# A change to a kernel

A Trainium2 kernel in Tile. Each change is traced through the code before it is run; then its result is given, and at the end why.

## The inputs

From the reference program:

~~~python
kernel_name = 'mk_adj_seq_d2_adj_512_3ed22e'
def setup_inputs(seed: int = 0):
    np.random.seed(seed)
    _w = jnp.asarray
    def _rec_inputs():
        import jax
        import jax.numpy as jnp
        _gk = jax.random.key(seed)
        x = 7.22e-05 + 1 * jax.random.normal(jax.random.fold_in(_gk, 1), (64, 256, 512), jnp.float32)
        _a = jax.random.bernoulli(jax.random.fold_in(_gk, 2), 0.03125, (64, 256, 256))
        _a = jnp.logical_or(_a, jnp.swapaxes(_a, -1, -2))
        _a = jnp.logical_or(_a, jnp.eye(256, dtype=bool))
        _af = _a.astype(jnp.float32)
        adj = _af
        return x, adj
    x, adj = _rec_inputs()
    def _L0_gnn_setup():
        import jax, jax.numpy as jnp
        import numpy as np
        BS, N, H = (8, 2048, 512)
        NEG_INF = -1000000000.0
        LEAKY_SLOPE = 0.01
        key = jax.random.key(seed)
        ks = jax.random.split(key, 8)
        feats = jax.random.normal(ks[0], (BS, N, H), dtype=jnp.float32)
        adj = jax.random.randint(ks[1], (BS, N, N), 0, 2).astype(jnp.float32)
        adj = jnp.maximum(adj, jnp.eye(N, dtype=jnp.float32)[None])
        s = 1.0 / np.sqrt(H)
        return {'feats': feats, 'adj_mat': adj, 'fc_w': jax.random.normal(ks[2], (H, H), dtype=jnp.float32) * s, 'fc_b': jax.random.normal(ks[3], (H,), dtype=jnp.float32) * s, 'q_w': jax.random.normal(ks[4], (1, H), dtype=jnp.float32) * s, 'q_b': jax.random.normal(ks[5], (1,), dtype=jnp.float32) * s, 'k_w': jax.random.normal(ks[6], (1, H), dtype=jnp.float32) * s, 'k_b': jax.random.normal(ks[7], (1,), dtype=jnp.float32) * s}
    _L0_gnn_all = _L0_gnn_setup()
    _L0_gnn_in = {k: v for k, v in _L0_gnn_all.items() if k in ('fc_w', 'fc_b', 'q_w', 'q_b', 'k_w', 'k_b', )}
    del _L0_gnn_all
    def _L1_gnn_setup():
        import jax, jax.numpy as jnp
        import numpy as np
        NUM_HEADS = 8
        EPS = 1e-09
        key = jax.random.key(seed)
        ks = jax.random.split(key, 8)
        B, N, D = (2, 2048, 512)
        s = 1.0 / np.sqrt(D)
        x = jax.random.normal(ks[0], (B, N, D), dtype=jnp.float32)
        adjacency = jax.random.uniform(ks[1], (B, N, N), dtype=jnp.float32)
        W_q = jax.random.normal(ks[2], (D, D), dtype=jnp.float32) * s
        W_k = jax.random.normal(ks[3], (D, D), dtype=jnp.float32) * s
        W_v = jax.random.normal(ks[4], (D, D), dtype=jnp.float32) * s
        b_q = jnp.zeros((D,), jnp.float32)
        b_k = jnp.zeros((D,), jnp.float32)
        b_v = jnp.zeros((D,), jnp.float32)
        w_g = jax.random.normal(ks[5], (2 * D,), dtype=jnp.float32) * (1.0 / np.sqrt(2 * D))
        b_g = jnp.zeros((), jnp.float32)
        return {'x': x, 'adjacency': adjacency, 'W_q': W_q, 'b_q': b_q, 'W_k': W_k, 'b_k': b_k, 'W_v': W_v, 'b_v': b_v, 'w_g': w_g, 'b_g': b_g}
    _L1_gnn_all = _L1_gnn_setup()
    _L1_gnn_in = {k: v for k, v in _L1_gnn_all.items() if k in ('W_q', 'b_q', 'W_k', 'b_k', 'W_v', 'b_v', 'w_g', 'b_g', )}
    del _L1_gnn_all
    return {
        "x": x,
        "adj": adj,
        "L0_gnn_fc_w": _L0_gnn_in["fc_w"],
        "L0_gnn_fc_b": _L0_gnn_in["fc_b"],
        "L0_gnn_q_w": _L0_gnn_in["q_w"],
        "L0_gnn_q_b": _L0_gnn_in["q_b"],
        "L0_gnn_k_w": _L0_gnn_in["k_w"],
        "L0_gnn_k_b": _L0_gnn_in["k_b"],
        "L1_gnn_W_q": _L1_gnn_in["W_q"],
        "L1_gnn_b_q": _L1_gnn_in["b_q"],
        "L1_gnn_W_k": _L1_gnn_in["W_k"],
        "L1_gnn_b_k": _L1_gnn_in["b_k"],
        "L1_gnn_W_v": _L1_gnn_in["W_v"],
        "L1_gnn_b_v": _L1_gnn_in["b_v"],
        "L1_gnn_w_g": _L1_gnn_in["w_g"],
        "L1_gnn_b_g": _L1_gnn_in["b_g"],
    }
~~~

## The kernel

This version passes the check below.

~~~python
from contextlib import ExitStack
import concourse.bass as bass
import concourse.tile as tile
from concourse import act_sets
from concourse import mybir
from concourse.bass import ts
from concourse.masks import make_identity
from concourse._compat import with_exitstack
F32 = mybir.dt.float32
I32 = mybir.dt.int32
AF = mybir.ActivationFunctionType
ALU = mybir.AluOpType
AX = mybir.AxisListType
ENGINES = {getattr(mybir.EngineType, e) for e in ("PE", "DVE", "Activation", "Pool", "SP")}
P = 128
LOWEST = -3.4028234663852886e38
R_LOW, R_HIGH = 1e-20, 1e25
@with_exitstack
def kernel_body(
    ctx: ExitStack,
    tc: tile.TileContext,
    x: bass.AP,
    adj: bass.AP,
    fc_w: bass.AP,
    fc_b: bass.AP,
    q_w: bass.AP,
    q_b: bass.AP,
    k_w: bass.AP,
    k_b: bass.AP,
    W_q: bass.AP,
    b_q: bass.AP,
    W_k: bass.AP,
    b_k: bass.AP,
    W_v: bass.AP,
    b_v: bass.AP,
    w_g: bass.AP,
    b_g: bass.AP,
    out: bass.AP,
):
    nc = tc.nc
    NB, N, D = x.shape
    NH = 8
    HD = D // NH
    B = 32
    RS = P // 4
    NC = D // P
    TPG = N // P
    GP = 2
    T = GP * TPG
    TOK = GP * N
    NG = NB // GP
    SCALE = 1.0 / HD**0.5
    HALF = D // 2
    xf = x.rearrange("b n d -> (b n) d")
    af = adj.rearrange("b n m -> (b n) m")
    of = out.rearrange("b n d -> (b n) d")
    const = ctx.enter_context(tc.tile_pool(name="const", bufs=1))
    both = [i for i, a in enumerate(act_sets.SETS) if a.name == "natural_log_exp_and_others"]
    nc.scalar.add_instruction(
        mybir.InstLoadActFuncSet(
            name=nc.get_next_instruction_name(), act_func_set_id=both[0], ins=[], outs=[]
        )
    )
    ident = const.tile([P, P], F32, tag="ident", name="ident")
    make_identity(nc, ident)
    eps = const.tile([P, 1], F32, tag="eps", name="eps")
    nc.gpsimd.memset(eps, 1e-9)
    def column(src, tag, pool=const, q=nc.sync):
        t = pool.tile([P, NC], F32, tag=tag, name=tag)
        q.dma_start(t, src.rearrange("(c p) -> p c", p=P))
        return t
    def row(src, tag, pool=const):
        n = src.shape[0]
        t = pool.tile([P, n], F32, tag=tag, name=tag)
        nc.sync.dma_start(t, src.unsqueeze(0).to_broadcast([P, n]))
        return t
    def weights(src, tag, pool):
        t = pool.tile([P, NC, D], F32, tag=tag, name=tag)
        nc.sync.dma_start(t, src.rearrange("(c p) d -> p c d", p=P))
        return t
    def transposed_weights(w, pool, psum, copy):
        t = pool.tile([P, NC, D], F32, tag="fcT", name="fcT")
        for hc in range(NC):
            pt = psum.tile([P, 512], F32, tag="bank", name=f"pfc_{hc}")
            for oc in range(NC):
                nc.tensor.transpose(pt[:, ts(oc, P)], w[:, oc, ts(hc, P)], ident)
            copy(t[:, hc, :], pt)
        return t
    wk_row = const.tile([P, D], F32, tag="wk_row", name="wk_row")
    wq_row = const.tile([P, D], F32, tag="wq_row", name="wq_row")
    kqc = const.tile([P, 1], F32, tag="kqc", name="kqc")
    recip0 = const.tile([P, NG, T], F32, tag="recip0", name="recip0")
    recip1 = const.tile([P, NG, GP, 2, N // B], F32, tag="recip1", name="recip1")
    def fast():
        main = ExitStack()
        with main:
            one = main.enter_context(tc.tile_pool(name="one", bufs=1))
            wts = main.enter_context(tc.tile_pool(name="wts", bufs=1))
            two = main.enter_context(tc.tile_pool(name="two", bufs=2))
            four = main.enter_context(tc.tile_pool(name="four", bufs=4))
            six = main.enter_context(tc.tile_pool(name="six", bufs=6))
            ps = main.enter_context(
                tc.tile_pool(name="ps", bufs=4, space=bass.MemoryType.PSUM)
            )
            psc = main.enter_context(
                tc.tile_pool(name="psc", bufs=2, space=bass.MemoryType.PSUM)
            )
            def bank(name):
                return ps.tile([P, 512], F32, tag="bank", name=name)
            def pair(name):
                return psc.tile([P, 2, 512], F32, tag="pair", name=name)
            dram = main.enter_context(
                tc.tile_pool(name="dram", bufs=2, space=bass.MemoryType.DRAM)
            )
            def load_adj(g):
                a_sb = one.tile([P, TPG, GP * N // B, B], F32, tag="adj", name=f"adj_{g}")
                src = af[ts(g, TOK), :].rearrange(
                    "(b r) (j q c) -> q r j b c", r=B, q=P // B, c=B
                )
                for q in range(P // B):
                    nc.sync.dma_start(a_sb[q * B : (q + 1) * B], src[q])
                return a_sb
            def load_x(g):
                x_sb = one.tile([P, T, D], F32, tag="x", name=f"x_{g}")
                nc.sync.dma_start(x_sb, xf[ts(g, TOK), :].rearrange("(t p) d -> p t d", p=P))
                return x_sb
            ones = const.tile([P, 2, RS], F32, tag="ones", name="ones")
            nc.gpsimd.memset(ones, 0.0)
            for n in range(2):
                nc.gpsimd.memset(ones[:, n, n : n + 1], 1.0)
            fc_nat = one.tile([P, T, D], F32, tag="xT", name="fc_nat")
            nc.scalar.dma_start(fc_nat, fc_w.rearrange("(c p) h -> p c h", p=P))
            qw_col = column(q_w.rearrange("a h -> (a h)"), "qw_col")
            kw_col = column(k_w.rearrange("a h -> (a h)"), "kw_col")
            fcb_col = column(fc_b, "fcb_col")
            qb = row(q_b, "qb")
            kb = row(k_b, "kb")
            x_0, adj_0 = load_x(0), load_adj(0)
            wq_sb = weights(W_q, "wq", wts)
            wk_sb = weights(W_k, "wk", wts)
            wv_sb = weights(W_v, "wv", wts)
            bq_col = column(b_q, "bq_col")
            bk_col = column(b_k, "bk_col")
            wgc_row = row(w_g[D : 2 * D], "wgc_row")
            bv_col = column(b_v, "bv_col")
            def row_of_x(col, dst, name):
                pw = bank(name)
                for oc in range(NC):
                    nc.tensor.matmul(
                        pw, lhsT=col[:, oc : oc + 1].to_broadcast([P, P]), rhs=fc_nat[:, oc, :],
                        start=(oc == 0), stop=(oc == NC - 1),
                    )
                nc.scalar.copy(dst, pw)
            def constant():
                pk = bank("pk")
                for n, col in enumerate((qw_col, kw_col)):
                    for oc in range(NC):
                        nc.tensor.matmul(
                            pk[:, 0:1], lhsT=col[:, oc : oc + 1].to_broadcast([P, P]),
                            rhs=fcb_col[:, oc : oc + 1],
                            start=(n == 0 and oc == 0), stop=(n == 1 and oc == NC - 1),
                        )
                nc.vector.scalar_tensor_tensor(kqc, pk[:, 0:1], qb, kb, ALU.add, ALU.add)
            def block(w, r, c):
                return w[:, 2 * r : 2 * r + 2, c * HALF : (c + 1) * HALF]
            def blocks_of_weights(w, name):
                a11, a12, a21, a22 = (block(w, f, o) for o, f in ((0, 0), (0, 1), (1, 0), (1, 1)))
                s = wts.tile([P, 3, 2, HALF], F32, tag=f"{name}_s", name=f"{name}_s")
                nc.vector.tensor_tensor(s[:, 1], a11, a21, ALU.subtract)
                nc.vector.tensor_tensor(a21, a21, a22, ALU.add)
                nc.vector.tensor_tensor(s[:, 0], a21, a11, ALU.subtract)
                nc.vector.tensor_tensor(s[:, 2], a12, s[:, 0], ALU.subtract)
                return {1: a11, 2: a12, 3: s[:, 2], 4: a22, 5: a21, 6: s[:, 0], 7: s[:, 1]}
            def blocks_of_tokens(xT, name):
                b11, b12, b21, b22 = (block(xT, f, k) for f, k in ((0, 0), (0, 1), (1, 0), (1, 1)))
                s = one.tile([P, 4, 2, N], F32, tag="tb", name=name)
                sums = ((b12, b11), (b22, s[:, 0]), (b22, b12), (b21, s[:, 1]))
                def issue(n):
                    nc.vector.tensor_tensor(s[:, n], *sums[n], ALU.subtract)
                return {1: b11, 2: b21, 3: b22, 4: s[:, 3], 5: s[:, 0], 6: s[:, 1], 7: s[:, 2]}, issue
            class Product:
                def __init__(self, name, a, b, out, rows, bias=None):
                    self.name, self.a, self.b, self.out = name, a, b, out
                    self.rows, self.bias = rows, bias
                def add(self, n, dst, start):
                    l, r = (self.b[n], self.a[n]) if self.rows else (self.a[n], self.b[n])
                    for m in range(2):
                        for k in range(2):
                            nc.tensor.matmul(
                                dst[:, m, :], lhsT=l[:, k, ts(m, P)], rhs=r[:, k, :],
                                start=(start and m == 0 and k == 0), stop=(m == 1 and k == 1),
                                skip_group_check=True,
                            )
                def fresh(self, n):
                    dst = bank(f"{self.name}_{n}").rearrange("p (m k) -> p m k", m=2)
                    self.add(n, dst, True)
                    return dst
                def read(self, dst, src, o):
                    if self.bias is None:
                        nc.scalar.copy(dst, src)
                        return
                    for m in range(2):
                        nc.scalar.activation(
                            dst[:, m], src[:, m], AF.Identity,
                            bias=self.bias[:, 2 * o + m : 2 * o + m + 1],
                        )
                def keep(self, src, o, n):
                    s = four.tile([P, 2, HALF], F32, tag="s", name=f"{self.name}_s{n}")
                    self.read(s, src, o)
                    return s
                def sum(self, o, k, src, s):
                    nc.vector.tensor_tensor(self.out(o, k), src, s, ALU.add)
                def p1(self):
                    self.r = self.fresh(1)
                def keep_1(self):
                    self.s1 = self.keep(self.r, 0, 1)
                def p2(self):
                    self.r1 = self.fresh(2)
                def sum_00(self):
                    self.sum(0, 0, self.r1, self.s1)
                def p6(self):
                    self.add(6, self.r, False)
                    self.s2 = self.keep(self.r, 1, 2)
                def p7(self):
                    self.r2 = self.fresh(7)
                def p5(self):
                    self.add(5, self.r, False)
                    self.s4 = self.keep(self.r, 1, 4)
                def sum_11(self):
                    self.sum(1, 1, self.r2, self.s4)
                def p3(self):
                    self.add(3, self.r, False)
                    self.read(self.out(0, 1), self.r, 0)
                def p4(self):
                    self.add(4, self.r2, False)
                def sum_10(self):
                    self.sum(1, 0, self.r2, self.s2)
            class Mixed(Product):
                def __init__(self, name, a, b, out, to, r):
                    super().__init__(name, a, b, out, True)
                    self.to, self.recip = to, r
                def keep(self, src, o, n):
                    k = n // 4
                    s = four.tile([P, 2, HALF], F32, tag="s", name=f"{self.name}_s{n}")
                    for m in range(2):
                        nc.scalar.mul(s[:, m], src[:, m], self.recip[:, TPG * k + m : TPG * k + m + 1])
                    nc.gpsimd.tensor_tensor(s, s, self.out(o, k), ALU.add)
                    return s
                def sum(self, o, k, src, s):
                    dst = self.to(o, k)
                    for m in range(2):
                        nc.vector.scalar_tensor_tensor(
                            dst[:, m], src[:, m], self.recip[:, TPG * k + m : TPG * k + m + 1],
                            s[:, m], ALU.mult, ALU.add,
                        )
                def p3(self):
                    self.add(3, self.r, False)
                def sum_01(self):
                    self.sum(0, 1, self.r, self.out(0, 1))
            def dot_rows(src, w_row, init, dst, name):
                junk = one.tile([P, D], F32, tag="junk", name=name)
                nc.vector.tensor_tensor_reduce(
                    out=junk, in0=src, in1=w_row, scale=1.0, scalar=init,
                    op0=ALU.mult, op1=ALU.add, accum_out=dst,
                )
            class Group:
                def __init__(self, g):
                    self.g = g
                    self.kq = two.tile([P, 2, T], F32, tag="kq", name=f"kq_{g}")
                def load_adj(self):
                    self.a = load_adj(self.g)
                def load_x(self):
                    self.x = load_x(self.g)
                def dot_k(self, t):
                    dot_rows(
                        self.x[:, t, :], wk_row, kqc, self.kq[:, 0, t : t + 1], f"jk_{self.g}_{t}"
                    )
                def dot_q(self, t):
                    dot_rows(
                        self.x[:, t, :], wq_row, 0.0, self.kq[:, 1, t : t + 1], f"jq_{self.g}_{t}"
                    )
                def adjt(self):
                    g = self.g
                    self.am = two.tile([P, TPG, GP, N], F32, tag="am", name=f"am_{g}")
                    self.e0 = one.tile([P, TPG, GP, N], F32, tag="e0", name=f"e0_{g}")
                    flat = "p j g i -> p (j g i)"
                    am, e0 = self.am.rearrange(flat), self.e0.rearrange(flat)
                    nc.vector.transpose(am, self.a.rearrange("p j b c -> p (j b c)"))
                    nc.vector.tensor_scalar(e0, am, 1.0, 1e9, ALU.subtract, ALU.mult)
                def add_eps(self):
                    am = self.am.rearrange("p j g i -> p (j g i)")
                    nc.scalar.activation(am, am, AF.Identity, bias=eps)
                def queries(self):
                    pt = bank(f"qrow_{self.g}")
                    for t in range(T):
                        nc.tensor.transpose(
                            pt[:, ts(t, P)], self.kq[:, 1, t : t + 1].to_broadcast([P, P]),
                            ident,
                        )
                    self.qrow = one.tile([P, P, T], F32, tag="qrow", name=f"qrow_{self.g}")
                    nc.scalar.copy(self.qrow.rearrange("p n t -> p t n"), pt.rearrange("p (t n) -> p t n", t=T))
                def spread(self):
                    q = dram.tile([TOK], F32, tag="q", name=f"q_{self.g}")
                    nc.sync.dma_start(q.rearrange("(p t) -> p t", p=P), self.kq[:, 1, :])
                    self.qrow = one.tile([P, P, T], F32, tag="qrow", name=f"qrow_{self.g}")
                    nc.sync.dma_start(
                        self.qrow.rearrange("p n t -> p (n t)"),
                        q.unsqueeze(0).to_broadcast([P, TOK]),
                    )
                def weights(self, jc):
                    e = self.e0[:, jc].rearrange("p g i -> p (g i)")
                    for gr in range(GP):
                        t = gr * TPG + jc
                        eg = self.e0[:, jc, gr].rearrange("p (t n) -> p t n", t=TPG)
                        nc.vector.scalar_tensor_tensor(
                            eg, self.qrow[:, :, ts(gr, TPG)].rearrange("p n t -> p t n"),
                            self.kq[:, 0, t : t + 1], eg, ALU.add, ALU.add,
                        )
                    nc.vector.scalar_tensor_tensor(e, e, 0.01, e, ALU.mult, ALU.max)
                    nc.scalar.activation(e, e, AF.Exp)
                def sums(self):
                    sm = bank(f"sm0_{self.g}")[:, 0:P]
                    for jc in range(TPG):
                        for t in range(T):
                            gr, ic = divmod(t, TPG)
                            nc.tensor.matmul(
                                sm[ts(t, RS), :], lhsT=ones[:, 0, :], rhs=self.e0[:, jc, gr, ts(ic, P)],
                                start=(jc == 0), stop=(jc == TPG - 1), tile_position=(0, t * RS),
                            )
                    self.sms = one.tile([P, P], F32, tag="sms", name=f"sms_{self.g}")
                    nc.scalar.copy(self.sms, sm)
                def recip(self):
                    pt = bank(f"rc_{self.g}")[:, 0:P]
                    nc.tensor.transpose(pt, self.sms, ident)
                    nc.vector.reciprocal(
                        recip0[:, self.g, :], pt.rearrange("p (t r) -> p t r", t=T)[:, :, 0]
                    )
                def mix(self, c):
                    g = self.g
                    if c == 0:
                        def of_tokens(src):
                            return lambda o, k: src[
                                :, TPG * k : TPG * (k + 1), o * HALF : (o + 1) * HALF
                            ]
                        self.yT = one.tile([P, NC, TOK], F32, tag="xT", name=f"yT_{g}")
                        self.x1 = one.tile([P, T, D], F32, tag="x1", name=f"x1_{g}")
                        b, self.ysum = blocks_of_tokens(self.yT, f"tb_{g}")
                        self.pf = Mixed(
                            f"pf_{g}", a_w["fc"], b, of_tokens(self.x), of_tokens(self.x1), recip0[:, g, :]
                        )
                    y = bank(f"y_{g}_{c}")
                    for gr in range(GP):
                        for j in range(TPG):
                            nc.tensor.matmul(
                                y[:, ts(gr, N)], lhsT=self.x[:, gr * TPG + j, ts(c, P)],
                                rhs=self.e0[:, j, gr, :],
                                start=(gr == 0 and j == 0), stop=(gr == GP - 1 and j == TPG - 1),
                                skip_group_check=True,
                            )
                    nc.scalar.copy(self.yT[:, c, :], y)
                def x1t(self, t):
                    g = self.g
                    if not hasattr(self, "x1T"):
                        def to(dst):
                            return lambda o, k: block(dst, o, k)
                        def to_v(o, k):
                            return self.v[:, TPG * k : TPG * (k + 1), o * HALF : (o + 1) * HALF]
                        self.x1T = one.tile([P, NC, TOK], F32, tag="xT", name=f"x1T_{g}")
                        self.c = two.tile([P, T], F32, tag="c", name=f"c_{g}")
                        self.qT = one.tile([P, NC, TOK], F32, tag="qT", name=f"qT_{g}")
                        self.kT = one.tile([P, NC, TOK], F32, tag="kT", name=f"kT_{g}")
                        self.v = one.tile([P, T, D], F32, tag="v", name=f"v_{g}")
                        b, self.xsum = blocks_of_tokens(self.x1T, f"t1b_{g}")
                        self.pv = Product(f"pv_{g}", a_w["v"], b, to_v, True)
                        self.pq = Product(f"pq_{g}", a_w["q"], b, to(self.qT), False, bq_col)
                        self.pk = Product(f"pk_{g}", a_w["k"], b, to(self.kT), False, bk_col)
                    pt = bank(f"x1Tp_{g}_{t}")
                    for c in range(NC):
                        nc.tensor.transpose(pt[:, ts(c, P)], self.x1[:, t, ts(c, P)], ident)
                    for c in range(NC):
                        nc.scalar.activation(
                            self.x1T[:, c, ts(t, P)], pt[:, ts(c, P)], AF.Identity,
                            bias=fcb_col[:, c : c + 1],
                        )
                def keys(self, t):
                    dot_rows(
                        self.x1[:, t, :], wgc_row, 0.0, self.c[:, t : t + 1], f"jc_{self.g}_{t}"
                    )
                def residual(self, gr):
                    self.xv = one.tile([P, NC, N], F32, tag="oTs", name=f"xv_{self.g}_{gr}")
                    for c in range(NC):
                        nc.scalar.activation(
                            self.xv[:, c], self.x1T[:, c, ts(gr, N)], AF.Identity,
                            bias=bv_col[:, c : c + 1],
                        )
                def turn_residual(self, gr):
                    if gr == 0:
                        self.xb = {}
                    self.xb[gr] = two.tile([P, NC * N], F32, tag="xb", name=f"xb_{self.g}_{gr}")
                    nc.vector.transpose(self.xb[gr], self.xv.rearrange("p c i -> p (c i)"))
                def scores(self, u):
                    g, (gr, hg) = self.g, divmod(u, 2)
                    if u == 0:
                        self.e, self.esum, self.oTs, self.sms1 = {}, {}, {}, {}
                    for jc in range(TPG):
                        t = gr * TPG + jc
                        sc = pair(f"sc_{g}_{u}_{jc}").rearrange("p a (b i) -> p a b i", b=2)
                        for pr in range(2):
                            for par in range(2):
                                rows = slice(par * HD, (par + 1) * HD)
                                nc.tensor.matmul(
                                    sc[:, par, pr, :],
                                    lhsT=self.kT[rows, 2 * hg + pr, ts(t, P)],
                                    rhs=self.qT[rows, 2 * hg + pr, ts(gr, N)],
                                    start=True,
                                    stop=True,
                                )
                        e = six.tile([P, 2, 2, N], F32, tag="e", name=f"e_{g}_{u}_{jc}")
                        nc.scalar.activation(e, sc, AF.Exp, bias=self.c[:, t : t + 1], scale=SCALE)
                        self.e[u, jc] = e
                def factor(self, u, jc):
                    ef = self.e[u, jc].rearrange("p a b i -> p (a b) i")
                    nc.vector.tensor_tensor(
                        ef, ef,
                        self.am[:, jc, u // 2, :].unsqueeze(1).to_broadcast([P, 4, N]), ALU.mult,
                    )
                def both(self, u):
                    self.esum[u] = two.tile([P, 2, 2, N], F32, tag="es", name=f"es_{self.g}_{u}")
                    nc.vector.tensor_tensor(self.esum[u], self.e[u, 0], self.e[u, 1], ALU.add)
                def attend(self, gr):
                    g = self.g
                    self.oTs[gr] = one.tile([P, 2, 512], F32, tag="oTs", name=f"oTs_{g}_{gr}")
                    for hg in range(2):
                        po = bank(f"oT_{g}_{gr}_{hg}")
                        oT = po.rearrange("p (r i) -> p r i", r=2)
                        for pr in range(2):
                            for jc in range(TPG):
                                for par in range(2):
                                    h = 4 * hg + 2 * pr + par
                                    nc.tensor.matmul(
                                        oT[par * HD : (par + 1) * HD, pr, :],
                                        lhsT=self.v[:, gr * TPG + jc, ts(h, HD)],
                                        rhs=self.e[2 * gr + hg, jc][:, par, pr, :],
                                        start=(jc == 0),
                                        stop=(jc == TPG - 1),
                                    )
                        nc.scalar.copy(self.oTs[gr][:, hg, :], po)
                    sm = bank(f"sm_{g}_{gr}")[:, 0:N]
                    for hg in range(2):
                        for n in range(4):
                            nc.tensor.matmul(
                                sm[ts(n, RS), :], lhsT=ones[:, hg, :],
                                rhs=self.esum[2 * gr + hg][:, n // 2, n % 2, :],
                                start=(hg == 0), stop=(hg == 1), tile_position=(0, n * RS),
                                skip_group_check=True,
                            )
                    self.sms1[gr] = one.tile([P, N], F32, tag="sms1", name=f"sms1_{g}_{gr}")
                    nc.scalar.copy(self.sms1[gr], sm)
                def turn(self, gr):
                    g = self.g
                    self.osb = two.tile([P, NC * N], F32, tag="osb", name=f"osb_{g}_{gr}")
                    nc.vector.transpose(self.osb, self.oTs[gr].rearrange("p a i -> p (a i)"))
                    self.st = one.tile([P, N], F32, tag="st", name=f"st_{g}_{gr}")
                    nc.vector.transpose(self.st, self.sms1[gr])
                def divide(self, gr):
                    g, nb = self.g, N // B
                    rc = recip1[:, g, gr]
                    nc.vector.reciprocal(rc, self.st.rearrange("p (b c) -> p c b", c=B)[:, 0:2, :])
                    rs = two.tile([P, 2, 2, nb], F32, tag="rs", name=f"rs_{g}_{gr}")
                    nc.vector.tensor_copy(rs, rc.unsqueeze(2).to_broadcast([P, 2, 2, nb]))
                    for q in range(4):
                        m = q ^ 1
                        nc.vector.tensor_copy(
                            rs[q * B : (q + 1) * B, :, m % 2, :], rc[m * B : (m + 1) * B]
                        )
                    blocks = self.osb.rearrange("p (m c) -> p m c", c=B)
                    nc.vector.tensor_tensor(
                        blocks, blocks,
                        rs.rearrange("p a n b -> p (a n b)").unsqueeze(2).to_broadcast(
                            [P, NC * nb, B]
                        ), ALU.mult,
                    )
                def complete(self, gr):
                    nc.vector.tensor_tensor(self.osb, self.osb, self.xb[gr], ALU.add)
                def store(self, gr):
                    dst = of[ts(self.g * GP + gr, N), :].rearrange(
                        "(b r) (n q c) -> q r n b c", r=B, q=P // B, c=B
                    )
                    src = self.osb.rearrange("p (n b c) -> p n b c", n=NC, c=B)
                    for q in range(P // B):
                        nc.sync.dma_start(dst[q], src[q * B : (q + 1) * B])
            def in_range(lo, hi, name):
                n0, n1 = (hi - lo) * T, (hi - lo) * T * NH
                ok = two.tile([P, n0 + n1], F32, tag="es", name=f"ok_{name}")
                for src, a, b in ((recip0[:, lo:hi].rearrange("p g t -> p (g t)"), 0, n0),
                                  (recip1[:, lo:hi].rearrange("p g a h b -> p (g a h b)"), n0, n0 + n1)):
                    nc.vector.tensor_scalar(ok[:, a:b], src, R_LOW, None, ALU.is_ge)
                    nc.vector.scalar_tensor_tensor(
                        ok[:, a:b], src, R_HIGH, ok[:, a:b], ALU.is_le, ALU.mult
                    )
                okp = const.tile([P, 1], F32, tag=f"okp_{name}", name=f"okp_{name}")
                nc.vector.tensor_reduce(okp, ok, AX.X, ALU.min)
                return okp
            def step(a, f, n):
                def of(group):
                    def issue(pieces):
                        for piece in pieces.split():
                            name, *args = piece.split(":")
                            if group is None:
                                continue
                            target = group
                            if "." in name:
                                part, name = name.split(".")
                                target = getattr(group, part)
                            getattr(target, name)(*map(int, args))
                    return issue
                A, F, X = of(a), of(f), of(n)
                X("load_adj")
                A("pv.sum_11 scores:0 pv.p3 pv.p4 factor:0:0 factor:0:1 pv.sum_10 both:0")
                A("scores:1")
                F("mix:0 mix:1")
                A("factor:1:0 factor:1:1 both:1")
                F("ysum:0 mix:2 mix:3")
                A("scores:2 attend:0")
                F("sums ysum:1 ysum:2 ysum:3")
                A("factor:2:0 factor:2:1 turn:0")
                F("pf.p1 recip pf.keep_1 pf.p2 pf.p6")
                A("both:2")
                F("pf.sum_00 pf.p7 pf.p5")
                A("divide:0 complete:0 scores:3")
                F("pf.sum_11 pf.p3")
                A("factor:3:0")
                F("pf.sum_01 pf.p4 pf.sum_10")
                A("factor:3:1 both:3")
                X("load_x")
                A("store:0")
                if a is None:
                    a_w["v"] = blocks_of_weights(wv_sb, "v")
                F("x1t:2 x1t:3 x1t:0 x1t:1")
                A("attend:1")
                F("xsum:0 xsum:1 xsum:2 xsum:3 keys:2 keys:3 keys:0 keys:1")
                F("pq.p1 pq.keep_1 pq.p2 pq.sum_00 pq.p6 pq.p7")
                X("dot_q:0 dot_q:1 dot_q:2 dot_q:3 spread")
                A("turn:1")
                F("pq.p5 pk.p1 pk.keep_1 pq.sum_11")
                A("divide:1 complete:1 store:1")
                F("pq.p3 pq.p4 pq.sum_10")
                X("adjt")
                F("pk.p2 pk.p6 pk.sum_00 pk.p7 pk.p5 residual:0")
                X("dot_k:0 dot_k:1 dot_k:2 dot_k:3")
                F("pk.sum_11 turn_residual:0 pv.p1 pv.keep_1 pk.p3 residual:1 pk.p4 pk.sum_10")
                F("turn_residual:1")
                X("add_eps")
                F("pv.p2 pv.p6 pv.sum_00 pv.p7 pv.p5")
                X("weights:0 weights:1")
            def last_step(a):
                def A(pieces):
                    for piece in pieces.split():
                        name, *args = piece.split(":")
                        target = a
                        if "." in name:
                            part, name = name.split(".")
                            target = getattr(a, part)
                        getattr(target, name)(*map(int, args))
                A("pv.sum_11 scores:0 pv.p3 pv.p4 factor:0:0 factor:0:1 pv.sum_10 scores:1")
                A("both:0 factor:1:0 factor:1:1 both:1 scores:2 factor:2:0 factor:2:1 both:2")
                A("attend:0 scores:3 turn:0 factor:3:0 factor:3:1 both:3")
                A("attend:1 divide:0 complete:0 store:0 turn:1 divide:1 complete:1 store:1")
            with tc.manual_schedule(engines=ENGINES):
                f = Group(0)
                f.x, f.a = x_0, adj_0
                row_of_x(qw_col, wq_row, "pq_row")
                for t in range(T):
                    f.dot_q(t)
                f.adjt()
                f.add_eps()
                row_of_x(kw_col, wk_row, "pk_row")
                constant()
                for t in range(T):
                    f.dot_k(t)
                fcT = transposed_weights(fc_nat, wts, ps, nc.scalar.copy)
                f.queries()
                f.weights(0)
                f.weights(1)
                a, a_w = None, {}
                for name, wt in (("fc", fcT), ("q", wq_sb), ("k", wk_sb)):
                    a_w[name] = blocks_of_weights(wt, name)
                for g in range(NG):
                    n = Group(g + 1) if g + 1 < NG else None
                    step(a, f, n)
                    a, f = f, n
                    if g == NG - 2:
                        ok_0 = in_range(0, NG - 4, "0")
                last_step(a)
            okp = in_range(NG - 4, NG, "1")
            nc.vector.tensor_tensor(okp, okp, ok_0, ALU.min)
            pk = bank("pok")
            nc.tensor.transpose(pk[0:1, 0:P], okp, ident)
            oks = one.tile([1, 2], F32, tag="oks", name="oks")
            nc.vector.tensor_reduce(oks[:, 0:1], pk[0:1, 0:P], AX.X, ALU.min)
            nc.vector.tensor_copy(flag, oks[:, 0:1])
    def general(pool):
        w = dict(
            fcb_row=row(fc_b, "fcb_row", pool), bv_row=row(b_v, "bv_row", pool),
            wga_row=row(w_g[0:D], "wga_row", pool), wgc_row=row(w_g[D : 2 * D], "gwgc_row", pool),
            bg=row(b_g, "bg", pool), bq_col=column(b_q, "gbq_col", pool),
            bk_col=column(b_k, "gbk_col", pool),
        )
        w["wv_sb"] = weights(W_v, "gwv", pool)
        w["wq_sb"] = weights(W_q, "gwq", pool)
        w["wk_sb"] = weights(W_k, "gwk", pool)
        fc_nat = weights(fc_w, "gfc", pool)
        with tc.tile_pool(name="gwps", bufs=2, space=bass.MemoryType.PSUM) as wps:
            fcT = transposed_weights(fc_nat, pool, wps, nc.vector.tensor_copy)
        with tc.For_i(0, NG, 1) as g, ExitStack() as stack:
            one = stack.enter_context(tc.tile_pool(name="gone", bufs=1))
            ps = stack.enter_context(
                tc.tile_pool(name="gps", bufs=4, space=bass.MemoryType.PSUM)
            )
            def bank(name):
                return ps.tile([P, 512], F32, tag="gbank", name=name)
            def tile_of(shape, name):
                return one.tile([P, *shape], F32, tag=name, name=name)
            tok = bass.ds(g * TOK, TOK)
            x_sb = tile_of([T, D], "gx")
            nc.sync.dma_start(x_sb, xf[tok, :].rearrange("(t p) d -> p t d", p=P))
            a_sb = tile_of([T, N], "ga")
            nc.sync.dma_start(a_sb, af[tok, :].rearrange("(t p) m -> p t m", p=P))
            def transposed(src, name):
                dst = tile_of([NC, TOK], name)
                for c in range(NC):
                    pt = bank(f"{name}p{c}")
                    for t in range(T):
                        nc.tensor.transpose(pt[:, ts(t, P)], src[:, t, ts(c, P)], ident)
                    nc.vector.tensor_copy(dst[:, c, :], pt)
                return dst
            def product(dst, lhsT, rhs):
                for c in range(NC):
                    nc.tensor.matmul(
                        dst, lhsT=lhsT(c), rhs=rhs(c), start=(c == 0), stop=(c == NC - 1)
                    )
            def dots(src, w_row, init, name):
                dst = tile_of([T], name)
                for t in range(T):
                    junk = tile_of([D], "gjunk")
                    nc.vector.tensor_tensor_reduce(
                        out=junk, in0=src[:, t, :], in1=w_row, scale=1.0, scalar=init,
                        op0=ALU.mult, op1=ALU.add, accum_out=dst[:, t : t + 1],
                    )
                return dst
            def as_row(col, name):
                pt = bank(f"{name}p")
                for t in range(T):
                    nc.tensor.transpose(
                        pt[:, ts(t, P)], col[:, t : t + 1].to_broadcast([P, P]), ident
                    )
                dst = tile_of([TOK], name)
                nc.vector.tensor_copy(dst, pt)
                return dst
            def softmax(e, sums):
                mx = tile_of([1], "gmx")
                nc.vector.tensor_reduce(mx, e, AX.X, ALU.max, negate=True)
                nc.scalar.activation(e, e, AF.Exp, bias=mx, accum_out=sums)
            xT = transposed(x_sb, "gxT")
            kcol = dots(x_sb, wk_row, kqc, "gk")
            qcol = dots(x_sb, wq_row, 0.0, "gq")
            krow = as_row(kcol, "gkr")
            fpg = tile_of([T, D], "gfp")
            e0 = tile_of([T, N], "ge0")
            sm = tile_of([T], "gsm")
            neg = tile_of([T, N], "gneg")
            nc.vector.tensor_scalar(neg, a_sb, 1.0, 1e9, ALU.subtract, ALU.mult)
            for t in range(T):
                pf = bank(f"gpf{t}")
                product(pf, lambda c: xT[:, c, ts(t, P)], lambda c: fcT[:, c, :])
                nc.vector.tensor_tensor(fpg[:, t, :], pf, w["fcb_row"], ALU.add)
                e = e0[:, t, :]
                nc.vector.scalar_tensor_tensor(
                    e, krow[:, ts(t // TPG, N)], qcol[:, t : t + 1], neg[:, t, :],
                    ALU.add, ALU.add,
                )
                nc.vector.scalar_tensor_tensor(e, e, 0.01, e, ALU.mult, ALU.max)
                softmax(e, sm[:, t : t + 1])
            nc.vector.reciprocal(sm, sm)
            e0T = tile_of([TPG, TOK], "ge0T")
            for j in range(TPG):
                pt = bank(f"gpe{j}")
                for t in range(T):
                    nc.tensor.transpose(pt[:, ts(t, P)], e0[:, t, ts(j, P)], ident)
                nc.vector.tensor_copy(e0T[:, j, :], pt)
            x1 = tile_of([T, D], "gx1")
            for t in range(T):
                po = bank(f"gpo{t}")
                for j in range(TPG):
                    nc.tensor.matmul(
                        po, lhsT=e0T[:, j, ts(t, P)], rhs=fpg[:, (t // TPG) * TPG + j, :],
                        start=(j == 0), stop=(j == TPG - 1),
                    )
                nc.vector.scalar_tensor_tensor(
                    x1[:, t, :], po, sm[:, t : t + 1], x_sb[:, t, :], ALU.mult, ALU.add
                )
            x1T = transposed(x1, "gx1T")
            acol = dots(x1, w["wga_row"], w["bg"], "gac")
            ccol = dots(x1, w["wgc_row"], 0.0, "gcc")
            crow = as_row(ccol, "gcr")
            bm = tile_of([T, N], "gbm")
            nc.scalar.activation(bm, a_sb, AF.Ln, bias=eps)
            for t in range(T):
                nc.vector.scalar_tensor_tensor(
                    bm[:, t, :], crow[:, ts(t // TPG, N)], acol[:, t : t + 1], bm[:, t, :],
                    ALU.add, ALU.add,
                )
            qT = tile_of([NC, TOK], "gqT")
            kT = tile_of([NC, TOK], "gkT")
            for dst, wt, b, s in (
                (qT, w["wq_sb"], w["bq_col"], SCALE), (kT, w["wk_sb"], w["bk_col"], 1.0)
            ):
                for dc in range(NC):
                    pp = bank(f"gpp{dc}")
                    product(pp, lambda c: wt[:, c, ts(dc, P)], lambda c: x1T[:, c, :])
                    nc.vector.tensor_scalar(
                        dst[:, dc, :], pp, b[:, dc : dc + 1], s, ALU.add, ALU.mult
                    )
            v = tile_of([T, D], "gv")
            for t in range(T):
                pp = bank(f"gpv{t}")
                product(pp, lambda c: x1T[:, c, ts(t, P)], lambda c: w["wv_sb"][:, c, :])
                nc.vector.tensor_tensor(v[:, t, :], pp, w["bv_row"], ALU.add)
            og = tile_of([T, D], "gog")
            for t in range(T):
                j0 = (t // TPG) * TPG
                for h in range(NH):
                    rows = slice((h % 2) * HD, (h % 2 + 1) * HD)
                    sc = bank(f"gsc{t}_{h}")
                    nc.tensor.matmul(
                        sc[:, 0:N], lhsT=qT[rows, h // 2, ts(t, P)],
                        rhs=kT[rows, h // 2, j0 * P : j0 * P + N], start=True, stop=True,
                    )
                    e = tile_of([N], "ge")
                    nc.vector.tensor_tensor(e, sc[:, 0:N], bm[:, t, :], ALU.add)
                    s1 = tile_of([1], "gs1")
                    softmax(e, s1)
                    nc.vector.reciprocal(s1, s1)
                    pt = bank(f"get{t}_{h}")
                    for j in range(TPG):
                        nc.tensor.transpose(pt[:, ts(j, P)], e[:, ts(j, P)], ident)
                    eT = tile_of([N], "geT")
                    nc.vector.tensor_copy(eT, pt[:, 0:N])
                    o = bank(f"go{t}_{h}")
                    for j in range(TPG):
                        nc.tensor.matmul(
                            o[:, 0:HD], lhsT=eT[:, ts(j, P)], rhs=v[:, j0 + j, ts(h, HD)],
                            start=(j == 0), stop=(j == TPG - 1),
                        )
                    nc.vector.scalar_tensor_tensor(
                        og[:, t, ts(h, HD)], o[:, 0:HD], s1, x1[:, t, ts(h, HD)],
                        ALU.mult, ALU.add,
                    )
            nc.sync.dma_start(of[tok, :].rearrange("(t p) d -> p t d", p=P), og)
    flag = const.tile([1, 1], I32, tag="flag", name="flag")
    fast()
    fine = nc.values_load(flag[0:1, 0:1], min_val=0, max_val=1,
                          skip_runtime_bounds_check_because="it is a product of comparisons")
    with tc.If(fine == 0):
        with tc.tile_pool(name="gw", bufs=1) as pool:
            general(pool)
_INS = [
    "x", "adj",
    "L0_gnn_fc_w", "L0_gnn_fc_b", "L0_gnn_q_w", "L0_gnn_q_b", "L0_gnn_k_w", "L0_gnn_k_b",
    "L1_gnn_W_q", "L1_gnn_b_q", "L1_gnn_W_k", "L1_gnn_b_k", "L1_gnn_W_v", "L1_gnn_b_v",
    "L1_gnn_w_g", "L1_gnn_b_g",
]
_OUTS = [((64, 256, 512), "float32")]
def kernel(**inputs):
    import numpy as _np
    import concourse.bacc as _bacc
    import concourse.tile as _tile
    from concourse import mybir as _mybir
    from concourse.bass_utils import run_bass_kernel_spmd as _run
    nc = _bacc.Bacc("TRN2", target_bir_lowering=False, num_devices=1)
    arrays, args = {}, []
    for name in _INS:
        a = _np.ascontiguousarray(inputs[name])
        if a.ndim == 0:
            a = a.reshape(1)
        arrays[f"in_{name}_dram"] = a
        args.append(nc.dram_tensor(f"in_{name}_dram", a.shape, _mybir.dt.from_np(a.dtype), kind="ExternalInput").ap())
    for i, (shape, dtype) in enumerate(_OUTS):
        dt = _mybir.dt.from_np(_np.dtype(dtype))
        args.append(nc.dram_tensor(f"out_{i}_dram", shape, dt, kind="ExternalOutput").ap())
    with _tile.TileContext(nc) as tc:
        kernel_body(tc, *args)
    r = _run(nc, [arrays], core_ids=[0])
    got = tuple(r.results[0][f"out_{i}_dram"] for i in range(len(_OUTS)))
    return got[0]
~~~

## The check

Each version is built for the chip and then run in the instruction-level simulator with its race detector on. The run must end, and the outputs must be finite and agree with the reference within bounds. A version can fail by a data race, a semaphore race, a deadlock, NaN or inf, wrong values, a read of memory that it has not written, or a refusal by the build. The simulator fills memory that was never written with NaN and refuses most reads of bytes that still belong to an earlier tile. Tile gives a tile its slot at its first write; tiles of one tag take their slots in the order in which the code first writes them, while other ready work may be reordered; a deadlock over slots is found when the kernel is built. The race detector takes semaphore waits and drains, with what follows from them, as order. Queue order serves between TensorE's matmuls and transposes, except in the row-tile case below; on another engine it does not order a compute instruction's write after an earlier compute instruction's read, whatever the distance. It also counts as data races, when nothing orders them, two engines on one PSUM bank and 32-partition quadrant, reads included; two matmuls from different row tiles of one tiling mode into one bank and quadrant; and two Pool instructions in which different Q7 cores both read or both write the same 16 partitions, the cores being counted from each operand's start partition. A wait on an engine's compute instruction covers its earlier compute instructions. Most reads of SBUF or PSUM bytes last written under another tensor's name are refused, padding included.

## Change 1, to the kernel above

~~~diff
--- before.py
+++ after.py
@@ -415,7 +415,12 @@
                                     start=True,
                                     stop=True,
                                 )
-                        e = six.tile([P, 2, 2, N], F32, tag="e", name=f"e_{g}_{u}_{jc}")
+                        if g == NG - 1 and u == 3:
+                            if jc == 0:
+                                last = one.tile([P, 2, 2, 2, N], F32, tag="x", name="e_last")
+                            e = last[:, jc]
+                        else:
+                            e = six.tile([P, 2, 2, N], F32, tag="e", name=f"e_{g}_{u}_{jc}")
                         nc.scalar.activation(e, sc, AF.Exp, bias=self.c[:, t : t + 1], scale=SCALE)
                         self.e[u, jc] = e
                 def factor(self, u, jc):
@@ -445,6 +450,8 @@
                                         stop=(jc == TPG - 1),
                                     )
                         nc.scalar.copy(self.oTs[gr][:, hg, :], po)
+                def sums_1(self, gr):
+                    g = self.g
                     sm = bank(f"sm_{g}_{gr}")[:, 0:N]
                     for hg in range(2):
                         for n in range(4):
@@ -462,7 +469,7 @@
                     nc.vector.transpose(self.osb, self.oTs[gr].rearrange("p a i -> p (a i)"))
                     self.st = one.tile([P, N], F32, tag="st", name=f"st_{g}_{gr}")
                     nc.vector.transpose(self.st, self.sms1[gr])
-                def divide(self, gr):
+                def reciprocals(self, gr):
                     g, nb = self.g, N // B
                     rc = recip1[:, g, gr]
                     nc.vector.reciprocal(rc, self.st.rearrange("p (b c) -> p c b", c=B)[:, 0:2, :])
@@ -473,6 +480,10 @@
                         nc.vector.tensor_copy(
                             rs[q * B : (q + 1) * B, :, m % 2, :], rc[m * B : (m + 1) * B]
                         )
+                    return rs
+                def divide(self, gr):
+                    nb = N // B
+                    rs = self.reciprocals(gr)
                     blocks = self.osb.rearrange("p (m c) -> p m c", c=B)
                     nc.vector.tensor_tensor(
                         blocks, blocks,
@@ -482,6 +493,31 @@
                     )
                 def complete(self, gr):
                     nc.vector.tensor_tensor(self.osb, self.osb, self.xb[gr], ALU.add)
+                def finish(self, gr):
+                    g, nb = self.g, N // B
+                    self.st = one.tile([P, N], F32, tag="st", name=f"st_{g}_{gr}")
+                    nc.vector.transpose(self.st, self.sms1[gr])
+                    rs = self.reciprocals(gr)
+                    self.osb = two.tile([P, NC * N], F32, tag="osb", name=f"osb_{g}_{gr}")
+                    dst = of[ts(g * GP + gr, N), :].rearrange(
+                        "(b r) (n q c) -> q r n b c", r=B, q=P // B, c=B
+                    )
+                    for hg in range(2):
+                        o = self.osb[:, ts(hg, 512)]
+                        blocks = o.rearrange("p (m c) -> p m c", c=B)
+                        nc.vector.transpose(o, self.oTs[gr][:, hg, :])
+                        nc.vector.tensor_tensor(
+                            blocks, blocks,
+                            rs[:, hg].rearrange("p n b -> p (n b)").unsqueeze(2).to_broadcast(
+                                [P, 2 * nb, B]
+                            ), ALU.mult,
+                        )
+                        nc.vector.tensor_tensor(o, o, self.xb[gr][:, ts(hg, 512)], ALU.add)
+                        src = o.rearrange("p (n b c) -> p n b c", n=2, c=B)
+                        for q in range(P // B):
+                            (nc.sync, nc.scalar)[q % 2].dma_start(
+                                dst[q][:, 2 * hg : 2 * hg + 2], src[q * B : (q + 1) * B]
+                            )
                 def store(self, gr):
                     dst = of[ts(self.g * GP + gr, N), :].rearrange(
                         "(b r) (n q c) -> q r n b c", r=B, q=P // B, c=B
@@ -521,7 +557,7 @@
                 F("mix:0 mix:1")
                 A("factor:1:0 factor:1:1 both:1")
                 F("ysum:0 mix:2 mix:3")
-                A("scores:2 attend:0")
+                A("scores:2 attend:0 sums_1:0")
                 F("sums ysum:1 ysum:2 ysum:3")
                 A("factor:2:0 factor:2:1 turn:0")
                 F("pf.p1 recip pf.keep_1 pf.p2 pf.p6")
@@ -537,7 +573,7 @@
                 if a is None:
                     a_w["v"] = blocks_of_weights(wv_sb, "v")
                 F("x1t:2 x1t:3 x1t:0 x1t:1")
-                A("attend:1")
+                A("attend:1 sums_1:1")
                 F("xsum:0 xsum:1 xsum:2 xsum:3 keys:2 keys:3 keys:0 keys:1")
                 F("pq.p1 pq.keep_1 pq.p2 pq.sum_00 pq.p6 pq.p7")
                 X("dot_q:0 dot_q:1 dot_q:2 dot_q:3 spread")
@@ -550,22 +586,16 @@
                 X("dot_k:0 dot_k:1 dot_k:2 dot_k:3")
                 F("pk.sum_11 turn_residual:0 pv.p1 pv.keep_1 pk.p3 residual:1 pk.p4 pk.sum_10")
                 F("turn_residual:1")
+                if n is None:
+                    F("pv.p2 scores:0 pv.p6 pv.sum_00 factor:0:0 factor:0:1 scores:1 both:0 pv.p7")
+                    F("factor:1:0 factor:1:1 scores:2 both:1 pv.p5 pv.sum_11 factor:2:0 factor:2:1")
+                    F("scores:3 both:2 pv.p3 pv.p4 factor:3:0 pv.sum_10 factor:3:1 both:3")
+                    F("attend:0 sums_1:0 turn:0 divide:0 complete:0 store:0 sums_1:1 attend:1")
+                    F("finish:1")
+                    return
                 X("add_eps")
                 F("pv.p2 pv.p6 pv.sum_00 pv.p7 pv.p5")
                 X("weights:0 weights:1")
-            def last_step(a):
-                def A(pieces):
-                    for piece in pieces.split():
-                        name, *args = piece.split(":")
-                        target = a
-                        if "." in name:
-                            part, name = name.split(".")
-                            target = getattr(a, part)
-                        getattr(target, name)(*map(int, args))
-                A("pv.sum_11 scores:0 pv.p3 pv.p4 factor:0:0 factor:0:1 pv.sum_10 scores:1")
-                A("both:0 factor:1:0 factor:1:1 both:1 scores:2 factor:2:0 factor:2:1 both:2")
-                A("attend:0 scores:3 turn:0 factor:3:0 factor:3:1 both:3")
-                A("attend:1 divide:0 complete:0 store:0 turn:1 divide:1 complete:1 store:1")
             with tc.manual_schedule(engines=ENGINES):
                 f = Group(0)
                 f.x, f.a = x_0, adj_0
@@ -591,7 +621,6 @@
                     a, f = f, n
                     if g == NG - 2:
                         ok_0 = in_range(0, NG - 4, "0")
-                last_step(a)
             okp = in_range(NG - 4, NG, "1")
             nc.vector.tensor_tensor(okp, okp, ok_0, ALU.min)
             pk = bank("pok")
~~~

### Trace

1. Hunks in order.
 - `scores`: for the last group and `u == 3`, `e` becomes a slice of a new tile `last`, in pool `one`, tag `"x"`.
 - `attend`: the sums are split off as `sums_1`, which uses PSUM tag `bank`, reads `esum`, and writes tag `sms1`.
 - `divide`: its first half becomes `reciprocals`, which returns `rs`.
 - `finish` is new. It uses tags `st`, `osb`, `rs` and makes half-width stores on the sync and scalar queues.
 - `step`: `sums_1:0` and `sums_1:1` are added after the attends.
 - `step` with `n is None`: a new piece order for the last group, then `return`. `last_step` and its call are removed.

2. Constants: NB = 64, N = 256, D = 512, TPG = 2, GP = 2, T = 4, NG = 32, so the last group is 31. The sequence runs inside `tc.manual_schedule(engines=ENGINES)` with all five engines named. The code of that scheduler is not printed. Its name and the hand-interleaved pieces say that each engine issues in the written order, with cross-engine waits.

3. `last`: [P,2,2,2,256] is 8192 bytes per partition, and x_31 [P,4,512] is also 8192, so the slot does not grow. Does anything still read x_31? Its readers are `dot_q` and `dot_k` (step 30), `mix`, and the `Mixed` calls through `self.out`, up to `pf.sum_01 pf.p4 pf.sum_10`. All are written before `x1t`. `X("load_x")` does nothing when `n` is None. `last` is created at jc = 0 and reused at jc = 1 within one call. The activation writes each half before `factor:3:*`, `both:3` and `attend:1` read it. Closed.

4. Tag `e`, six slots: in the last step u = 0, 1, 2 take 2 each, which makes 6, and u = 3 takes none. Group 30's tiles were last read by `attend:0` and `attend:1`, all written before. So `scores:0` to `scores:3` can all run before `attend:0`. No wait cycle here.

5. PSUM: pv holds r (p1), r1 (p2, freed by sum_00) and r2 (p7), at most three of four `bank` slots. The `pair` tag has two slots, freed by the exps on ScalarE. The exps need e slots, which step 4 shows are free, or, in `scores:3`, the slot of `last`, which step 3 shows is free. Closed.

6. Tag `es`, pool `two`, two slots: `self.esum[u] = two.tile(..., tag="es")`. Last-group order on VectorE, from the new strings:
 - sum_00, factor:0:0, factor:0:1, both:0
 - factor:1:0, factor:1:1, both:1
 - sum_11, factor:2:0, factor:2:1, both:2
 - factor:3:0, pv.sum_10, factor:3:1, both:3

 `both:0` writes es_31_0 (first slot) and `both:1` writes es_31_1 (second slot). `both:2` needs a third slot.

 When is es_31_0 released? Its only reader is the matmul `rhs=self.esum[2 * gr + hg]` in `sums_1:0`. So `both:2` waits for TensorE's `sums_1:0`. That is possible when TensorE can run that far.

7. Can TensorE reach `sums_1:0`? Its written order is scores:3, pv.p3, pv.p4, attend:0, sums_1:0. `attend:0` at hg = 1 reads `self.v[:, gr * TPG + jc, ts(h, HD)]` for h = 4 to 7, that is v[:, 0:2, 256:512].

 Who writes those bytes? `to_v(o, k)` gives `self.v[:, TPG * k : TPG * (k + 1), o * HALF : (o + 1) * HALF]`. With o = 1, k = 0 this is exactly v[:, 0:2, 256:512], written by `sum_10`: `self.sum(1, 0, self.r2, self.s2)`, a VectorE `tensor_tensor`. In the string `scores:3 both:2 pv.p3 pv.p4 factor:3:0 pv.sum_10`, `pv.sum_10` comes after `both:2` on VectorE.

8. The ring is as follows. VectorE `both:2` waits for the release of es_31_0. The release waits for `sums_1:0`. That matmul stands behind `attend:0` on TensorE. `attend:0` needs v from `pv.sum_10`. `pv.sum_10` stands behind `both:2` on VectorE. The Trainium skill describes VectorE's queue as strict FIFO and TensorE's matmuls as starting and completing in program order, so a blocked head frees nothing behind it.

9. Did the old order have this ring? The removed `last_step` issued `pv.sum_10` in its first line, before `both:0`. Its `both:2` also waited for the sums inside `attend:0`, but all four v blocks were ready by then and TensorE could run ahead. So the old order waited there without closing a ring. In the steady step `both:2` follows `attend:0`.

10. Could the scheduler lift `pv.sum_10` ahead of the unready `both:2`? Under free scheduling it could, as other ready work may be reordered. Under the manual schedule the piece order would lose its meaning. The deciding lines of `manual_schedule` are not printed, so some doubt remains.

11. Remaining places. `oTs` (one slot): oTs_31_1 is first written in `attend:1`, after `turn:0` has read oTs_31_0. `sms1`: sms1_31_1 follows `turn:0`'s read. `st`: `finish` writes it after `divide:0` has read the old one. None of these forms a ring.

12. `finish` values: each half is `ts(hg, 512)`, 16 blocks of 32. `rs[:, hg]` is [P,2,8], broadcast to [P,16,32], which matches blocks (n, b). The destination slice `2 * hg : 2 * hg + 2` on n matches `n=2` in the source. VectorE's transpose in 32×32 blocks is the same on halves. The values are right and the operands are in SBUF.

13. Weighing: space, values and the reuse of tag `x` hold. The one serious fault is the `es` ring of steps 6 to 8, certain if each engine keeps its written order. It would be found over slots at the build, before any value is compared. The forecast is a deadlock; the doubt is whether ready work may pass `both:2`.

Verdict before the run: it deadlocks (chance of passing: 17 in 100).

### Result

The version deadlocked.

~~~text
DeadlockException: Deadlock detected!
Tile es_31_2_16281 (needed by I-16282, InstTensorTensor from kernel.py::434) is waiting for a slot of tag 'es' of pool 'two' (bufs=2); all of that tag's slots are held by es_31_0_16234, es_31_1_16257.
If the tiles on a line above must be live at the same time, raise bufs= for their tag or give some of them another tag.
  line 820, in kernel: with _tile.TileContext(nc) as tc:
~~~

## Trying a fix

Steps 6 to 8 already hold this fault. es_31_2 is the output of `both:2`; es_31_0 and es_31_1 fill the two slots of tag `es` until `sums_1:0`, behind `attend:0`, which needs v from `pv.sum_10`. Placing `both:2` after `pv.sum_10` opens the ring without another slot.

~~~diff
--- before.py
+++ after.py
@@ -590,5 +590,5 @@
                     F("pv.p2 scores:0 pv.p6 pv.sum_00 factor:0:0 factor:0:1 scores:1 both:0 pv.p7")
                     F("factor:1:0 factor:1:1 scores:2 both:1 pv.p5 pv.sum_11 factor:2:0 factor:2:1")
-                    F("scores:3 both:2 pv.p3 pv.p4 factor:3:0 pv.sum_10 factor:3:1 both:3")
+                    F("scores:3 pv.p3 pv.p4 factor:3:0 pv.sum_10 both:2 factor:3:1 both:3")
                     F("attend:0 sums_1:0 turn:0 divide:0 complete:0 store:0 sums_1:1 attend:1")
                     F("finish:1")
~~~

Everything `attend:0` reads, including v[:, 0:2, 256:512], is now written before VectorE reaches `both:2`. TensorE can then finish `sums_1:0`, which frees both es slots for `both:2` and `both:3`. No tile or byte is added. Tags `oTs`, `sms1`, `st` and `x` show no ring in the written order. The remaining risk is a fault hidden by the early stop, in `last` or the half-width stores of `finish`. Chance of passing: 88 in 100.

The patched version was refused by the build.

~~~text
ValueError: Unable to balance aps with more than 3 dims for APs out_0_dram and osb_31_1_16387 with shapes [32, 2, 8, 32] and [32, 16, 1, 32]; aps [[512, 32], [128, 2], [16384, 8], [1, 32]] and [[1024, 32], [32, 16], [1, 1], [1, 32]]
  Generated at kernel.py:518
  line 820, in kernel: with _tile.TileContext(nc) as tc:
~~~

### A second try, on top of the first

The first fault is gone; another that it hid now shows. The message names osb_31_1, the tile of `finish:1`. For n = 0 and 1, its half-width store has the destination [[512, 32], [128, 2], [16384, 8], [1, 32]]. The full-width `store` has 4 blocks of step 128, which fill the row step of 512, so r and n can merge into one run of 128 and leave three dims. Two blocks span only 256, so r, n, b and c stay four dims. The slice `2 * hg : 2 * hg + 2` set this off, for either half, and step 12 checked only its values. A repair has to give each transfer at most three dims. One DMA per block n does that and keeps the early store of each half; widening the store would undo it.

~~~diff
--- before.py
+++ after.py
@@ -516,7 +516,8 @@
                         src = o.rearrange("p (n b c) -> p n b c", n=2, c=B)
                         for q in range(P // B):
-                            (nc.sync, nc.scalar)[q % 2].dma_start(
-                                dst[q][:, 2 * hg : 2 * hg + 2], src[q * B : (q + 1) * B]
-                            )
+                            for m in range(2):
+                                (nc.sync, nc.scalar)[q % 2].dma_start(
+                                    dst[q][:, 2 * hg + m], src[q * B : (q + 1) * B, m]
+                                )
                 def store(self, gr):
                     dst = of[ts(self.g * GP + gr, N), :].rearrange(
~~~

Each destination becomes [[512, 32], [16384, 8], [1, 32]], three dims, and its source has shape [32, 8, 32], so the refusal should go. The blocks 2 * hg + m cover n = 0 to 3 once, with the same bytes as before. The count rises from 8 to 16 DMAs, over disjoint output bytes, with no new tile. The remaining risk is a race or wrong value that the build stops have hidden, which the written order does not suggest. Chance of passing: 88 in 100.

The patched version passed the check.

The run confirms both repairs together: `both:2` after `pv.sum_10` opens the ring, and one DMA per block `n` clears the refusal. The check also found the values right; the patched version was not run on a chip. The patch cures the faults. It gives up the early place of `both:2`, now behind `pv.sum_10`, and raises the stores of `finish:1` from 8 to 16. The first patch alone ended in the refusal.

## Why change 1 failed

The rule is slot reuse: a third tile of a two-slot tag is written only once an earlier one is released, and the release must not depend on work queued behind that write. It comes from Tile's slots together with the written order of VectorE's work, which the result shows was kept at `both:2`. Before the change, `last_step` issued `pv.sum_10` in its first line, ahead of `both:0`, so `attend:0` had all its inputs while `both:2` waited.

The second rule is that the two sides of a DMA must be brought to a common form of at most three dims, as the build's message states. `store` was protected by its full width, whose blocks fill the whole row step.

On a chip. The build stops while the instructions are being ordered, so no program exists and nothing reaches a chip.

The trace in hindsight. The forecast was right. Steps 6 to 8 decided it, and step 9 holds as well: the old order waited at `both:2` without closing a ring.

Steps 2 and 10 rested on the unprinted `manual_schedule`. The result settles the doubt of step 10 in effect: nothing lifted `pv.sum_10` past the blocked `both:2`.

The patched version keeps the arithmetic of `finish`, which bears out the values of step 12. That step compared the blocks of the store but did not count its dims, so the refusal went unseen, and step 13 took the ring for the one serious fault. The deadlock hid the refusal in the first run. The stores as first written were never run.

To carry over. When hand-ordered pieces are moved, count the live tiles of each tag against `bufs`, then follow the release of the oldest through the inputs of its reader, and of the work queued ahead of that reader, to see whether any is produced later on the queue that waits for the slot. Here the inputs of `sums_1:0` were ready; it was `attend:0`, ahead of it on TensorE, that lacked one. When a store is narrowed, count again the dims that no longer merge.
